# A change to a kernel

A Trainium2 kernel in raw Bass. Each change is traced through the code before it is run; then its result is given, and at the end why.

## The inputs

From the reference program:

~~~python
kernel_name = 'mk_audio_tower_d2_tok_audfeat768_r4_44afe1'
~~~

The reference program's inputs, by name, type and shape:

~~~text
x: float32 [64, 64, 192]
L0_tok_Wq: float32 [8, 16]
L0_tok_bq: float32 [8]
L0_tok_Wkv: float32 [16, 16]
L0_tok_bkv: float32 [8]
L0_attn_ln_w: float32 [192]
L0_attn_ln_b: float32 [192]
L0_attn_W_in: float32 [192, 1030]
L0_attn_conv_w: float32 [640, 1, 4]
L0_attn_conv_b: float32 [640]
L0_attn_A_log: float32 [6]
L0_attn_D: float32 [6]
L0_attn_dt_bias: float32 [6]
L0_attn_norm_w: float32 [384]
L0_attn_W_out: float32 [384, 192]
L0_ffn_w_fc: float32 [192, 6144]
L0_ffn_w_proj: float32 [6144, 192]
L0_ffn_w_gate: float32 [192, 8]
L1_attn_W_qkv: float32 [192, 576]
L1_attn_b_qkv: float32 [576]
L1_ffn_Wg: float32 [3, 192]
L1_ffn_W1: float32 [3, 192, 768]
L1_ffn_b1: float32 [3, 768]
L1_ffn_W2: float32 [3, 768, 192]
L1_ffn_b2: float32 [3, 192]
~~~

## The kernel

This version passes the check below. Parts that the changes do not touch are left out, as marked.

~~~python
from contextlib import ExitStack
from dataclasses import dataclass
from typing import Callable
import concourse.bass as bass
import math
import numpy as np
from concourse import mybir
F32 = mybir.dt.float32
BF16 = mybir.dt.bfloat16
F16 = mybir.dt.float16
F32R = mybir.dt.float32r
I32 = mybir.dt.int32
# ... lines 13 to 16 left out
P = 128
BLK = 32
D = 192
HD = 96
LEFT = D - 128
N_TOK = 2048
TILES = N_TOK // P
FR, FR2 = 16, 8
NH, HP = 6, 64
DI = NH * HP
# ... lines 27 to 30 left out
SB = 512
HID = 768
HC = HID // P
E1, E2 = 8, 3
# ... lines 35 to 38 left out
QKV = 3 * D + 1 + 2 * E2
# ... lines 40 to 43 left out
    decay = np.where(same32 & (diff >= 0), np.float32(0.99) ** np.maximum(diff, 0).astype(np.float32), 0) / np.sqrt(np.float32(D))
# ... lines 45 to 80 left out
        self.k, self.odd, self.i = k, odd, k * 2 + odd
def pipelined(eng, n, stages, depth, straight=False, steps=2):
    first = depth + 1
    first += (n - first) % steps
    def step(t, turn=0):
        for lag, stage in stages:
            i = t - lag
            if 0 <= i and (i < n or not isinstance(turn, int)):
                stage(Tile(turn * (steps // 2) + i // 2, i % 2))
    if straight or first >= n:
        for t in range(n + depth - 1):
            step(t)
        return
    for t in range(first):
        step(t)
    with eng.Fori(0, (n - first) // steps) as turn:
        for t in range(first, first + steps):
            step(t, turn)
    for t in range(n, n + depth - 1):
        step(t)
# ... lines 101 to 103 left out
def need_alone(eng, m, *counts):
    counts = [(sem, value if isinstance(value, int) else eng.snap(value)) for sem, value in counts]
    if not all(isinstance(value, int) for _, value in counts):
# ... lines 107 to 112 stand in the diff
def build(nc, dram):
    with ExitStack() as ctx:
        def sb(name, shape, dt=F32):
            return ctx.enter_context(nc.sbuf_tensor(name, shape, dt))
        m = Memory(nc, ctx, sb)
        ps = ctx.enter_context(nc.psum_tensor("psum", [P, 8, 512], F32))
        banks = [ps[:, n, :] for n in range(8)]
# ... lines 120 to 129 left out
        with ExitStack() as late:
            w = ExpertMemory(nc, late)
            with ExitStack() as first:
                w.hold_first(nc, first)
# ... lines 134 to 148 stand in the diff
        @block.sync
        def _(sp):
            run.sync(sp)
        @block.gpsimd
        def _(pool):
# ... lines 154 to 156 left out
        def _(pe):
# ... lines 158 to 160 left out
        def _(act):
# ... lines 162 to 164 left out
        def _(dve):
            routed.vector(dve)
            run.vector(dve)
class Memory:
    def __init__(self, nc, ctx, sb):
        table, at = constant_table()
        places, width = param_places()
# ... lines 172 to 185 left out
        self.w_qkv = sb("w_qkv", [HD + 1, 2, QKV])
# ... lines 187 to 197 left out
        self.score_slot = sb("score_by_slot", [P, T2])
        self.out_row = sb("out_row", [P, T2], U32)
# ... lines 200 to 204 left out
        self.w_qkv_loaded = ctx.enter_context(nc.semaphore("w_qkv_loaded"))
        self.qkv_zeroed = ctx.enter_context(nc.semaphore("qkv_zeroed"))
        self.wg_loaded = ctx.enter_context(nc.semaphore("wg_loaded"))
class Placed:
    def __init__(self, nc, at):
        self.nc, self.at = nc, at
    def __call__(self, name, shape, dt=F32):
        t = self.nc.alloc_sbuf_tensor_at(name, shape, dt, offset=self.at)
        self.at += -(-4 * math.prod(shape[1:]) // 32) * 32
        return t
STACK_LOADS = 4
E1_EARLY = 5
LOAD_AT = (4, 12, 20)
def load_stacked(sp, to, rows, n_exp, loaded):
    to = to.rearrange("p (e c h) -> p e c h", e=n_exp, c=2)
    rows = rows.rearrange("p (e c h) -> p e c h", e=n_exp, c=2)
    over = P - HD
    sp.dma_start(to[0:HD, :, 0, :], rows[:, :, 0, :]).then_inc(loaded, 16)
    sp.dma_start(to[HD:P, :, 0, :], rows[0:over, :, 1, :]).then_inc(loaded, 16)
    for top in (0, LEFT):
        sp.dma_start(to[top:top + LEFT, :, 1, :], rows[over:HD, :, 1, :]).then_inc(loaded, 16)
# ... lines 226 to 241 stand in the diff
        self.w1_high = place("w1_high", [P, E2 * 2 * HID], F32R)
        self.w2 = place("w2", [P, E2 * HC * D])
        self.b2 = place("b2", [P, E2 * D])
        self.b1 = place("b1_rows", [HD, per_part])
        self.b1_high = place("b1_high", [HD, per_part])
        self.b1_low = place("b1_low", [HD, per_part])
class SsmMemory:
    def __init__(self, nc, ctx):
        def sb(name, shape):
            return ctx.enter_context(nc.sbuf_tensor(name, shape, F32))
# ... lines 252 to 254 left out
    def hold_inputs(self, m):
        self.arena = m.w_fc_high
        split = 4 * N_TOK
        self.ut_parts = self.arena[0:HD + 1, 0:split].rearrange("p (w h n) -> p w h n", w=2, h=2)
        self.w_parts = self.arena[0:HD + 1, split:].rearrange("p (w h n) -> p w h n", w=2, h=2)
    def semaphore(self, name):
        self.semaphores.append(self.nc.alloc_semaphore(name))
        return self.semaphores[-1]
def merge_frames(nc, dram, m, s, banks):
    with ExitStack() as ctx:
        def sb(name, shape, dt=F32):
            return ctx.enter_context(nc.sbuf_tensor(name, shape, dt))
        def sem(name):
            return s.semaphore(name)
# ... lines 269 to 335 left out
                nc.tensor.transpose(ps_wv, wv_sel[:, :], c["ident"]).then_inc(wv_mm, 1)
# ... lines 337 to 357 left out
                    nc.tensor.transpose(ps_pt, pn[:, t.odd, :], c["ident"]).then_inc(pt_mm, 1)
# ... lines 359 to 389 left out
                        last = nc.tensor.transpose(ps_u[:, ch, :], u[:, t.odd, ch * HD:(ch + 1) * HD], c["ident"])
# ... lines 391 to 541 left out
def project_in(nc, dram, m, s, banks):
    with ExitStack() as ctx:
        def sb(name, shape, dt=F32):
            return ctx.enter_context(nc.sbuf_tensor(name, shape, dt))
        def sem(name):
            return s.semaphore(name)
# ... lines 548 to 555 left out
        proj, gate_out, tap3, taps, conv_silu = (sem(n) for n in ("projected", "gate_ready", "last_tap_done", "taps_done", "conv_ready"))
# ... lines 557 to 559 left out
        with nc.Block() as block:
            @block.tensor
            def _(pe):
                def superblock(j):
                    for kind, c, ch in chunks:
# ... lines 565 to 569 left out
                        for half, w, u in terms:
                            k = HD + 1 if half == 0 and u == 0 else HD
                            last = nc.tensor.matmul(bank_of[kind][c][:, :], s.w_parts[0:k, w, half, ch * P:(ch + 1) * P], s.ut_parts[0:k, u, half, bass.ds(j * SB, SB)],
                                                    start=(half, w, u) == terms[0], stop=(half, w, u) == terms[-1])
                        last.then_inc(proj, 1)
# ... lines 575 to 580 stand in the diff
                act.wait_ge(mag_done, 1)
                act.activation(ex[:, :], mag[:, :], ACT.Exp, scale=-1.0).then_inc(exp_done, 1)
                act.wait_ge(one_done, 1)
# ... lines 584 to 592 left out
                def silu(j, c):
                    act.wait_ge(taps, 3 * (5 * j + c + 1))
# ... lines 595 to 616 left out
            def _(dve):
# ... lines 618 to 647 left out
def state_space(nc, dram, m, s, ps):
    with ExitStack() as ctx:
        def sb(name, shape, dt=F32):
            return ctx.enter_context(nc.sbuf_tensor(name, shape, dt))
        def sem(name):
            return s.semaphore(name)
# ... lines 654 to 658 left out
        place = Placed(nc, m.parts_at + 4 * E1_EARLY * 2 * HID)
        mix = place("mix", [P, 2, NH, 4, BLK])
        xt = place("x_dt", [P, 2, DI])
# ... lines 662 to 691 left out
        with nc.Block() as block:
            @block.sync
            def _(sp):
# ... lines 695 to 697 left out
                def store(t):
                    sp.wait_ge(xf_done, t.i + 1)
                    sp.dma_start(dram["x1"][bass.ds(t.i * P, P), :], xf[:, t.odd, :]).then_inc(row_sent[t.odd], 16)
                pipelined(sp, TILES, [(8, store), (0, copy_tile)], 12)
                for sent in row_sent:
# ... lines 703 to 708 stand in the diff
                    pe.wait_ge(upto_done, t.i + 1)
                    need(pe, exp_done, t.i)
                    nc.tensor.matmul(ps_d, c["after"], a_upto[:, t.odd, :, :].rearrange("p h t -> p (h t)"), start=True, stop=True).then_inc(d_mm, 1)
# ... lines 712 to 716 left out
                        last = nc.tensor.transpose(ps_x[:, ch * P:(ch + 1) * P], xb[:, t.odd, ch, :], c["ident"])
# ... lines 718 to 735 left out
                    nc.tensor.matmul(ps_q[t.odd], sqs[:, t.odd, 1, :], c["ones"][:, 0:1], start=True, stop=True).then_inc(q_mm, 1)
                def turn(t):
# ... lines 738 to 740 left out
                        last = nc.tensor.transpose(ps_u[:, ch, :], xf[:, t.odd, ch * HD:(ch + 1) * HD], c["ident"])
# ... lines 742 to 769 left out
                def high_weights(t):
                    e = t.i - 6
                    if 0 <= e < E1_EARLY:
                        of_one = slice(e * 2 * HID, (e + 1) * 2 * HID)
                        act.activation(m.w_fc_high[:, of_one], m.w_fc[:, of_one], ACT.Identity).then_inc(m.w_fc_high_ready, 1)
# ... lines 775 to 876 left out
def pair_dispatch(nc, m, banks, w, ctx, room):
    def sb(name, shape, dt=F32):
        return ctx.enter_context(nc.sbuf_tensor(f"{name}_pairs", shape, dt))
    def sem(name):
        return ctx.enter_context(nc.semaphore(f"{name}_pairs"))
    c = m.c
    cols = 2 * TILES
    last = cols - 1
# ... lines 885 to 887 left out
    part = sb("tiles_part", [P, E1])
# ... lines 889 to 891 left out
    place = sb("places", [P, E1, cols])
# ... lines 893 to 901 left out
    zeroed, turned, one_hot_set, step, counted, gate_exp, in_tile_set, token_in_tile_set, row_set, in_row_set, far_squared, far_set, tokens_mm, tokens_set, experts_set = (sem(n) for n in (
        "zeroed", "narrow_constants", "one_hot_set", "step", "counted", "gate_exp", "in_tile_set", "token_in_tile_set", "row_set", "in_row_set", "squared", "last_rows_set",
        "tokens_product", "tokens_set", "experts_set"))
# ... lines 905 to 915 stand in the diff
                pe.wait_ge(far_set, 1)
            elif a % chunk == 0:
# ... lines 918 to 929 stand in the diff
                squared = act.activation(in_row[:, a, :], c["iota"], ACT.Square, bias=at[:, 2, a:a + 1])
            squared.then_inc(far_squared, 1)
# ... lines 932 to 942 stand in the diff
            done[0] += 1
            ins.then_inc(step, 1)
            dve.wait_ge(step, done[0])
        nc.vector.tensor_tensor(one_hot[:, :, :], m.pick[:, :].unsqueeze(1).to_broadcast([P, E1, cols]),
# ... lines 947 to 950 left out
        dve.wait_ge(zeroed, 2)
        nc.vector.tensor_tensor(own[:, :], run[:, 1:, last], run[:, 0:E1, last], ALU.subtract).then_inc(one_hot_set, 1)
# ... lines 953 to 987 left out
        nc.vector.tensor_scalar(m.expert1[:, :], expert_f[:, :], float(E1 - 1), None, ALU.min).then_inc(experts_set, 1)
        dve.wait_ge(gate_exp, 1)
        then(nc.vector.tensor_scalar(m.gate[:, :, 0], m.gate[:, :, 1], 1.0, None, ALU.add))
# ... lines 991 to 997 stand in the diff
        return ctx.enter_context(nc.semaphore(f"{name}_sequences"))
    c = m.c
    NS, UNITS = N_TOK // BLK, P // BLK
    col = sb("columns", [NS, 8])
    high, low_pick, slot, tile_part, tile, group, total, score = (col[:, n:n + 1] for n in range(8))
# ... lines 1003 to 1007 left out
    part = sb("tiles_part", [NS, 3, E2])
# ... lines 1009 to 1013 left out
    averaged, below, exp_done, zeroed, step, one_hot_set, counted, spread_set, spread_mm, tokens_set, experts_set, rows_set = (sem(n) for n in (
        "averaged", "below_best", "exp_ready", "zeroed", "step", "one_hot_set", "counted", "spread_set", "spread_product", "tokens_set", "experts_set", "rows_set"))
    ps_z, ps_before, ps_total = banks[0][0:NS, 0:E2], banks[1][0:NS, 0:E2], banks[2][0:NS, 0:E2]
    ps_row = banks[3][:, 0:3 * T2].rearrange("p (w t) -> p w t", w=3)
    def tensor(pe):
        of_seq = m.logits2[:, :].rearrange("p (s e) -> p s e", e=E2)
        for e in range(E2):
            last = nc.tensor.matmul(ps_z[:, e:e + 1], of_seq[:, :, e], c["ones"][:, 0:1], start=True, stop=True)
        last.then_inc(averaged, 1)
        pe.wait_ge(one_hot_set, 1)
        nc.tensor.matmul(ps_total, m.ones16[0:NS, 0:NS], one_hot[:, :], start=True, stop=True).then_inc(counted, 1)
# ... lines 1025 to 1030 stand in the diff
    def gpsimd(pool):
        nc.gpsimd.memset(tiles[:, 0:1], 0.0).then_inc(zeroed, 1)
    def vector(dve):
        done = [0]
        def then(ins):
            done[0] += 1
            ins.then_inc(step, 1)
            dve.wait_ge(step, done[0])
        dve.wait_ge(averaged, 1)
        then(nc.vector.reduce_max(high, ps_z, AX_X))
        nc.vector.tensor_scalar(less[:, 0, :], ps_z, high, None, ALU.subtract).then_inc(below, 1)
# ... lines 1042 to 1060 left out
        nc.vector.tensor_scalar(in_tile[:, 2, :], c["iota"][0:NS, 0:T2], tile, score, ALU.is_equal, ALU.mult).then_inc(spread_set, 1)
# ... lines 1062 to 1067 left out
        nc.vector.tensor_tensor(m.out_row[:, :], row_f[:, 1, :], row_f[:, 0, :], ALU.add)
        nc.vector.tensor_copy(m.score_slot[:, :], ps_row[:, 2, :]).then_inc(rows_set, 1)
        then(nc.vector.tensor_tensor(ended[:, :, :], c["iota"][0:NS, 0:T2].unsqueeze(2).to_broadcast([NS, T2, E2]),
# ... lines 1071 to 1078 stand in the diff
    terms = [(REST, HIGH, 0, P), (FIRST, LOW, 0, P), (ONES, LOW, 1, LEFT + 2) if biased else (STACK, LOW, 1, P), (FIRST, HIGH, 0, P), (STACK, HIGH, 1, P)]
    pieces = [(512, HID - 512), (0, 512)]
    at_once = 4
    def sb(name, shape, dt=F32):
        return ctx.enter_context(nc.sbuf_tensor(f"{name}_{tag}", shape, dt))
    def sem(name):
        return ctx.enter_context(nc.semaphore(f"{name}_{tag}"))
    c = m.c
    x = sb("rows_in", [P, 2, D + LEFT])
    xt = sb("rows_turned", [P, 2, 4, P], F32R)
# ... lines 1089 to 1091 left out
    warm = sb("gelu_warm", [P, 1])
# ... lines 1093 to 1095 left out
    if merge:
        h_rows, score_slot, out_row = merge
# ... lines 1098 to 1104 left out
    ps_t = [ps[:, 3, :], ps[:, 4, 0:256]]
# ... lines 1106 to 1125 left out
    def gpsimd(pool):
        def gather(t):
            need(pool, x_mm, t.i - 1)
            nc.gpsimd.indirect_dma_start(out=x[:, t.odd, 0:D], out_offset=None, in_=src,
                                         in_offset=bass.IndirectOffsetOnAxis(ap=tile_token[:, t.i:t.i + 1], axis=0)).then_inc(x_in[t.odd], 16)
            if merge:
                nc.gpsimd.indirect_dma_start(out=h[:, t.i, :], out_offset=None, in_=h_rows,
                                             in_offset=bass.IndirectOffsetOnAxis(ap=tile_token[:, t.i:t.i + 1], axis=0)).then_inc(x_in[t.odd], 16)
        def scatter(t):
            if t.i == 0:
                pool.wait_ge(routed.rows_set, 1)
# ... lines 1137 to 1139 left out
        pool.wait_ge(routed.tokens_set, 1)
        pipelined(pool, n_tiles, [(0, gather)] + ([(4, scatter)] if merge else []), 5 if merge else 1, straight=True)
    def tensor(pe):
# ... lines 1143 to 1148 stand in the diff
            need(pe, x_low, 2 * t.i)
            nc.tensor.transpose(ps_x[:, 0, :], x[:, t.odd, 0:P], c["ident"])
            nc.tensor.transpose(ps_x[:, 1, :], x[:, t.odd, P:2 * P], c["ident"]).then_inc(x_mm, 1)
        taken = {}
        def take_experts(first):
            some = range(first, min(first + at_once, n_tiles))
            _, values = nc.values_load_multi_w_load_instructions(tile_expert[0:1, some.start:some.stop], (mybir.EngineType.PE,), min_val=0, max_val=n_exp - 1,
                                                                   skip_runtime_bounds_check_because="the dispatch keeps it between 0 and the last expert")
# ... lines 1157 to 1165 stand in the diff
            for at, width in pieces:
                for x_part, w_part, block_of, k in terms:
                    last = nc.tensor.matmul(ps_h[t.odd][:, at:at + width], xt[0:k, t.odd, x_part, :],
                                            w_up[w_part][0:k, bass.ds((e * 2 + block_of) * HID + at, width)],
# ... lines 1170 to 1175 left out
                last = nc.tensor.transpose(ps_t[ch // 4][:, (ch % 4) * P:(ch % 4 + 1) * P], hid[:, t.odd, ch * P:(ch + 1) * P], c["ident"])
# ... lines 1177 to 1189 left out
        pipelined(pe, n_tiles, [(4, down), (3, turn_hidden), (2, up), (1, turn_rows)], 5, straight=True)
# ... lines 1191 to 1202 left out
        pipelined(act, n_tiles, [(2, activate), (1, take_rows)], 5, steps=4)
    def vector(dve):
        def low_weights(e):
            dve.wait_ge(m.w_fc_high_ready, e + 1)
            nc.vector.tensor_tensor(split.of_expert(m.w_fc_low, e), split.of_expert(m.w_fc, e), split.of_expert(m.w_fc_high, e), ALU.subtract).then_inc(split.low_ready, 1)
# ... lines 1208 to 1251 left out
def linear_attention(nc, dram, m, weights, ps):
    with ExitStack() as ctx:
        def sb(name, shape, dt=F32):
            return ctx.enter_context(nc.sbuf_tensor(name, shape, dt))
        def sem(name):
            return ctx.enter_context(nc.semaphore(name))
        c = m.c
        R, AHEAD, A_TO_B = D + 1, 4, 5
# ... lines 1260 to 1265 left out
        xn = sb("xn", [P, 2, D])
        xt = sb("rows_turned3", [HD + 1, 2, 2, P])
# ... lines 1268 to 1296 stand in the diff
            "folded_query_product", "value_product", "folded_query_out", "value_out", "gate_columns_out", "score2_product", "weights_ready", "attended2", "h4_ready",
            "sums_b", "mean_var_b", "shift_b", "xn_b_ready", "logits2_out"))
        def row(i):
            return m.h[:, i, 0:D]
        def of_expert(t, e):
            return t[:, e * 2 * HID:(e + 1) * 2 * HID]
        def slots(t):
            return slice(0 if t.i < TILES else 1, 2 if t.i >= A_TO_B else 1)
        with nc.Block() as block:
            @block.sync
            def _(sp):
                def store(t):
                    sp.wait_ge(xn_b, t.i + 1)
                    sp.dma_start(dram["x2"][t.i * P:(t.i + 1) * P, :], xn[:, t.odd, :]).then_inc(row_sent[t.odd], 16)
                def store_h(t):
                    sp.wait_ge(h4, t.i + 1)
                    sp.dma_start(dram["h4"][t.i * P:(t.i + 1) * P, :], row(t.i)).then_inc(h_sent, 16)
                over = HD // E2
                for e in range(E2):
                    bias = dram["w1"][HD:HD + 1, e * 2 * HID:e * 2 * HID + HID].rearrange("a (q j) -> (a q) j", q=over)
                    sp.dma_start(weights.b1[e * over:(e + 1) * over, :], bias).then_inc(b1_loaded, 16)
                def place_bias(t):
# ... lines 1319 to 1325 stand in the diff
                                             values[e * over:(e + 1) * over, :]).then_inc(b1_placed, 16)
                def load_next(t):
# ... lines 1328 to 1331 left out
                    if e < E2:
                        of_one = slice(e * HC * D, (e + 1) * HC * D)
                        sp.dma_start(weights.w2[:, of_one], dram["w2"][:, of_one]).then_inc(weights.w2_loaded, 16)
                    else:
                        sp.dma_start(weights.b2[:, :], dram["b2"].to_broadcast([P, E2 * D])).then_inc(weights.w2_loaded, 16)
# ... lines 1337 to 1342 left out
            def _(pool):
# ... lines 1344 to 1349 left out
                def roots(t):
# ... lines 1351 to 1353 left out
                    need(pool, h4, t.i - 7)
                    need(pool, xn_b, t.i - A_TO_B - 7)
                    need(pool, l_out, t.i - A_TO_B - 7)
                    nc.gpsimd.tensor_tensor(rstd[:, t.i % 8, at], ve[:, t.odd, at], c["minus_half"].to_broadcast([P, at.stop - at.start]), ALU.pow).then_inc(roots_done, 1)
# ... lines 1358 to 1382 stand in the diff
                def add_second(t):
                    dve.wait_ge(first_added, t.i + 1)
                    nc.vector.scalar_tensor_tensor(row(t.i), y[:, t.i % AHEAD, 1, :], m.gate[:, t.i, 1:2], row(t.i), ALU.mult, ALU.add).then_inc(h3, 1)
                def sum_a(t):
                    dve.wait_ge(h3, t.i + 1)
                    nc.vector.bn_stats(st[:, t.odd, 0, :], row(t.i)).then_inc(sums_a, 1)
                def moments_a(t):
# ... lines 1390 to 1392 left out
                def decay(t):
                    dve.wait_ge(s_mm, t.i + 1)
                    need(dve, o_mm, t.i - 1)
                    nc.vector.scalar_tensor_tensor(w[:, t.odd, :], ps_s, rstd[:, t.i % 8, 0:1], c["decay"], ALU.mult, ALU.mult).then_inc(w_out, 1)
                def residual(t):
                    dve.wait_ge(o_mm, t.i + 1)
                    dve.wait_ge(tail_out, t.i + 1)
                    nc.vector.scalar_tensor_tensor(m.h[:, t.i, 0:R + E2], ps_o, rstd[:, t.i % 8, 0:1], m.h[:, t.i, 0:R + E2], ALU.mult, ALU.add).then_inc(h4, 1)
                def sum_b(t):
                    dve.wait_ge(h4, t.i + 1)
                    nc.vector.bn_stats(st[:, t.odd, 1, :], row(t.i)).then_inc(sums_b, 1)
                def moments_b(t):
# ... lines 1405 to 1407 left out
                def set_shift(t):
                    dve.wait_ge(roots_done, t.i + A_TO_B + 1)
                    need(dve, xn_b, t.i - 1)
                    nc.vector.tensor_scalar(shift[:, t.odd:t.odd + 1], mv[:, 1 - t.odd, 1, 0:1], rstd[:, (t.i + A_TO_B) % 8, 1:2], -1.0, ALU.mult, ALU.mult).then_inc(shift_set, 1)
                def set_logits(t):
                    groups = P // BLK
# ... lines 1414 to 1424 stand in the diff
                        act.wait_ge(mv_a, t.i + 1)
                    if t.i >= A_TO_B:
                        act.wait_ge(mv_b, t.i - A_TO_B + 1)
                    need(act, roots_done, t.i - 1)
                    need(act, std_set, min(t.i - 1, TILES))
                    act.activation(ve[:, t.odd, at], mv[:, t.odd, at, 1], ACT.Identity, bias=c["eps"]).then_inc(eps_done, 1)
                def deviation(t):
                    if t.i < TILES:
                        act.wait_ge(roots_done, t.i + 1)
                        act.activation(m.h[:, t.i, D:D + 1], ve[:, t.odd, 0:1], ACT.Identity, scale=rstd[:, t.i % 8, 0:1]).then_inc(std_set, 1)
                def take_turned(t):
                    if t.i < TILES:
                        act.wait_ge(t_mm, t.i + 1)
                        need(act, s_mm, t.i - 1)
                        act.activation(xt[:, t.odd, :, :], ps_t, ACT.Identity).then_inc(t_out, 1)
                def take_products(t):
                    if t.i < TILES:
                        act.wait_ge(z_mm, t.i + 1)
                        act.activation(z[:, t.odd, :, :], ps_z[t.odd], ACT.Identity).then_inc(z_out, 1)
                        act.wait_ge(v_mm, t.i + 1)
                        need(act, o_mm, t.i - 1)
                        act.activation(v[:, t.odd, :], ps_v[t.odd][:, 0:R + E2], ACT.Identity, scale=rstd[:, t.i % 8, 0:1]).then_inc(v_out, 1)
                        act.activation(m.h[:, t.i, R:R + E2], ps_v[t.odd][:, R + E2:], ACT.Identity).then_inc(tail_out, 1)
                def norm_b(t):
                    if t.i >= A_TO_B:
                        i, odd = t.i - A_TO_B, 1 - t.odd
# ... lines 1451 to 1496 stand in the diff
                    for ch, cols in enumerate(chunk_cols):
# ... lines 1498 to 1511 stand in the diff
                        last = nc.tensor.matmul(ps_v[t.odd], xt[0:k, t.odd, ch, :], m.w_qkv[0:k, ch, 2 * D:], start=ch == 0, stop=ch == 1)
                    last.then_inc(v_mm, 1)
                def score(t):
# ... lines 1515 to 1519 left out
                def attend(t):
                    pe.wait_ge(w_out, t.i + 1)
# ... lines 1522 to 1528 stand in the diff
        return np.concatenate([a, np.zeros((P - a.shape[0], n), a.dtype)]) if a.shape[0] < P else a
    wkv = v["L0_tok_Wkv"]
    rows = {
# ... lines 1532 to 1559 left out
def kernel(**inputs):
# ... lines 1561 to 1564 left out
    dram = {n: nc.dram_tensor("in_" + n, a.shape, F32, kind="ExternalInput").ap() for n, a in arrays.items()}
    for n, shape in {**OUTPUTS, **DEBUG}.items():
        dram[n] = nc.dram_tensor(n, shape, F32, kind="ExternalOutput").ap()
    for n, shape in SCRATCH.items():
        dram[n] = nc.dram_tensor(n, shape, F32, kind="Internal").ap()
# ... lines 1570 to 1572 left out
~~~

## The check

Each version is built for the chip and then run in the instruction-level simulator with its race detector on. The run must end, and the outputs must be finite and agree with the reference within bounds. A version can fail by a data race, a semaphore race, a deadlock, NaN or inf, wrong values, a read of memory that it has not written, or a refusal by the build. The simulator fills memory that was never written with NaN and refuses most reads of bytes that still belong to an earlier tile. The race detector takes semaphore waits and drains, with what follows from them, as order. Queue order serves between TensorE's matmuls and transposes, except in the row-tile case below; on another engine it does not order a compute instruction's write after an earlier compute instruction's read, whatever the distance. It also counts as data races, when nothing orders them, two engines on one PSUM bank and 32-partition quadrant, reads included; two matmuls from different row tiles of one tiling mode into one bank and quadrant; and two Pool instructions in which different Q7 cores both read or both write the same 16 partitions, the cores being counted from each operand's start partition. A wait on an engine's compute instruction covers its earlier compute instructions. Most reads of SBUF or PSUM bytes last written under another tensor's name are refused, padding included.

## Change 1, to the kernel above

~~~diff
--- before.py
+++ after.py
@@ -107,6 +107,9 @@
         eng.wait_ge(m.loaded, 16)
     for sem, value in counts:
         need(eng, sem, value)
+def stay_busy(nc, m, to, count):
+    for _ in range(count):
+        nc.tensor.transpose(to, m.c["ident"], m.c["ident"])
 def after_first(eng, sem, turn, value):
     if not (isinstance(turn, int) and turn == 0):
         eng.wait_ge(sem, value)
@@ -134,15 +137,15 @@
                 room = first.enter_context(nc.sbuf_tensor("hidden_room_1", [P, 4 * HID], F32))
                 routed = pair_dispatch(nc, m, banks, w, first, room)
                 run = experts(nc, m, ps, 1, E1, T1, first, room, m.expert1, m.token1, routed, dram["x1"], dram["y1"], [m.w_fc_high, m.w_fc_low], w.w_proj, None,
-                              ACT.Gelu_apprx_tanh, (w.w_proj_loaded, 16), split=w, dram=dram)
+                              ACT.Gelu_apprx_tanh, (w.w_proj_loaded, 16), split=w, dram=dram, parts_ready=(w.low_ready, E1))
                 dispatch_and_run(nc, routed, run)
             w.hold_second(nc, late, m)
             linear_attention(nc, dram, m, w, ps)
             with ExitStack() as second:
                 room = second.enter_context(nc.sbuf_tensor("hidden_room_2", [P, 4 * HID], F32))
-                routed = sequence_dispatch(nc, m, banks, second)
+                routed = sequence_dispatch(nc, m, banks, w, second)
                 run = experts(nc, m, ps, 2, E2, T2, second, room, m.expert2, m.token2, routed, dram["x2"], dram["out"], [w.w1_high, w.w1_low], w.w2, w.b2,
-                              ACT.Gelu, (w.w2_loaded, 16 * (E2 + 1)), merge=(dram["h4"], m.score_slot, m.out_row))
+                              ACT.Gelu, (w.w2_loaded, 16 * (E2 + 1)), merge=(dram["h4"], m.score_slot, m.out_row), parts_ready=(w.w1_low_ready, 2 * E2))
                 dispatch_and_run(nc, routed, run)
 def dispatch_and_run(nc, routed, run):
     with nc.Block() as block:
@@ -226,16 +229,22 @@
 class ExpertMemory:
     def __init__(self, nc, ctx):
         self.w_proj = ctx.enter_context(nc.sbuf_tensor("w_proj", [P, E1 * HC * D], F32))
+        self.w1_at = -(-nc.sbuf_base // 32) * 32
         self.w1_low = ctx.enter_context(nc.sbuf_tensor("w1_low", [P, E2 * 2 * HID], F32R))
         self.w1 = self.w1_low[:, :].bitcast(F32)
         self.w_proj_loaded = ctx.enter_context(nc.semaphore("w_proj_loaded"))
         self.w1_loaded = ctx.enter_context(nc.semaphore("w1_loaded"))
         self.w2_loaded = ctx.enter_context(nc.semaphore("w2_loaded"))
+        self.w1_high_ready = ctx.enter_context(nc.semaphore("w1_high_ready"))
+        self.w1_low_ready = ctx.enter_context(nc.semaphore("w1_low_ready"))
     @staticmethod
     def of_expert(t, e):
         return t[:, e * 2 * HID:(e + 1) * 2 * HID]
     def hold_first(self, nc, ctx):
         self.low_ready = ctx.enter_context(nc.semaphore("w_fc_low_ready"))
+        place = Placed(nc, self.w1_at)
+        self.w_t = place("w_qkv_turned", [HD, 3, 2, D + 1])
+        self.centre = place("centring", [HD + 1, 2, D + 1])
     def hold_second(self, nc, ctx, m):
         place = Placed(nc, m.parts_at)
         per_part = E2 * HID // HD
@@ -575,6 +584,8 @@
                 superblock(0)
                 with pe.Fori(1, N_TOK // SB) as j:
                     superblock(j)
+                pe.wait_ge(taps, 3 * (5 * (N_TOK // SB - 1) + 1))
+                stay_busy(nc, m, banks[0][:, 0:P], 56)
             @block.scalar
             def _(act):
                 act.activation(e_a[:, :], p["A_log"], ACT.Exp).then_inc(ea_done, 1)
@@ -703,6 +714,7 @@
                     sp.wait_ge(sent, 16 * TILES // 2)
             @block.tensor
             def _(pe):
+                stay_busy(nc, m, ps[:, 7, 0:P], 8)
                 pe.wait_ge(wo_ready, 3)
                 pe.wait_ge(m.w_gate_loaded, 16)
                 def decay_and_bc(t):
@@ -905,11 +917,51 @@
     flat = "p e a -> p (e a)"
     ps_before, ps_total, ps_token = banks[0][:, 0:E1], banks[1][:, 0:E1], banks[2][:, 0:T1]
     chunk = 8
+    R = D + 1
+    chunk_rows, chunk_cols = (HD, R - HD), (slice(0, R - HD), slice(HD, R))
+    centre_set, diagonal_set, centre_ready, turned_mm, turned_out, values_mm, values_out, folded_mm, folded_out, gated_mm, gated_out = (sem(n) for n in (
+        "centring_set", "centring_diagonal_set", "centring_ready", "w_qkv_turned_mm", "w_qkv_turned_out", "values_centred_mm", "values_centred", "folded_mm", "folded", "value_gate_mm", "value_gate"))
+    two = "p (c n) -> p c n"
+    ps_wt = [banks[b][0:HD, 0:2 * R].rearrange(two, c=2) for b in (3, 4, 5)]
+    ps_cv = banks[6][0:HD + 1, 0:2 * (QKV - 2 * D)].rearrange(two, c=2)
+    ps_fold = banks[7][0:HD + 1, 0:2 * R].rearrange(two, c=2)
+    ps_vg = banks[7][0:HD + 1, 2 * R:2 * R + 2 * E2].rearrange(two, c=2)
+    def centre_and_turn(pe, n):
+        for ch in range(2):
+            d = slice(n * D + ch * HD, n * D + (ch + 1) * HD)
+            for part, k in enumerate(chunk_rows):
+                last = nc.tensor.matmul(ps_wt[n][:, ch, :], m.w_qkv[0:k, part, d], w.centre[0:k, part, :], start=part == 0, stop=part == 1)
+        last.then_inc(turned_mm, 1)
+    def centre_values(pe):
+        for part, cols_of in enumerate(chunk_cols):
+            for ch, k in enumerate(chunk_rows):
+                last = nc.tensor.matmul(ps_cv[:, part, :], w.centre[0:k, ch, cols_of], m.w_qkv[0:k, ch, 2 * D:], start=ch == 0, stop=ch == 1)
+        last.then_inc(values_mm, 1)
+    def fold(pe):
+        pe.wait_ge(turned_out, 2)
+        for part, cols_of in enumerate(chunk_cols):
+            for ch in range(2):
+                last = nc.tensor.matmul(ps_fold[:, part, :], w.w_t[:, 0, ch, cols_of], w.w_t[:, 1, ch, :], start=ch == 0, stop=ch == 1)
+        last.then_inc(folded_mm, 1)
+        pe.wait_ge(turned_out, 3)
+        pe.wait_ge(values_out, 1)
+        for part, cols_of in enumerate(chunk_cols):
+            for ch in range(2):
+                last = nc.tensor.matmul(ps_vg[:, part, :], w.w_t[:, 2, ch, cols_of], m.w_qkv[0:HD, ch, 3 * D + 1 + E2:], start=ch == 0, stop=ch == 1)
+        last.then_inc(gated_mm, 1)
     def tensor(pe):
+        pe.wait_ge(centre_ready, 1)
+        pe.wait_ge(m.w_qkv_loaded, 16 * 6)
+        pe.wait_ge(m.wg_loaded, 16)
+        pe.wait_ge(m.qkv_zeroed, 2)
+        centre_and_turn(pe, 0)
+        centre_and_turn(pe, 1)
         pe.wait_ge(turned, 2)
         pe.wait_ge(one_hot_set, 1)
         nc.tensor.matmul(ps_total, m.ones16[:, :], own[:, :], start=True, stop=True).then_inc(counted, 1)
         nc.tensor.matmul(ps_before, m.before16[:, :], own[:, :], start=True, stop=True).then_inc(counted, 1)
+        centre_and_turn(pe, 2)
+        centre_values(pe)
         pe.wait_ge(token_in_tile_set, 1)
         for a in range(cols):
             if a == cols - chunk:
@@ -918,12 +970,18 @@
                 pe.wait_ge(in_row_set, a // chunk + 1)
             done = nc.tensor.matmul(ps_token, in_row[:, a, :], token_in_tile[:, a, :], start=a == 0, stop=a == cols - 1)
         done.then_inc(tokens_mm, 1)
+        fold(pe)
+        pe.wait_ge(folded_out, 1)
+        pe.wait_ge(gated_out, 1)
     def scalar(act):
         act.activation(m.ones16[:, :], c["ones"], ACT.Identity).then_inc(turned, 1)
         act.activation(m.before16[:, :], c["before"], ACT.Identity).then_inc(turned, 1)
         act.activation(minus_iota[:, :], c["iota"], ACT.Identity, scale=-1.0).then_inc(turned, 1)
         act.wait_ge(step, 1)
         act.activation(m.gate[:, :, 1], m.gate[:, :, 1], ACT.Exp).then_inc(gate_exp, 1)
+        for n in range(2):
+            act.wait_ge(turned_mm, n + 1)
+            act.activation(w.w_t[:, n, :, :], ps_wt[n], ACT.Identity).then_inc(turned_out, 1)
         def mark_last_rows():
             act.wait_ge(row_set, 1)
             for a in range(cols - chunk, cols):
@@ -932,11 +990,29 @@
             act.wait_ge(far_squared, 1)
             act.activation(in_row[:, cols - chunk:, :], in_row[:, cols - chunk:, :], ACT.Relu, bias=1.0, scale=-1.0).then_inc(far_set, 1)
         mark_last_rows()
+        act.wait_ge(turned_mm, 3)
+        act.activation(w.w_t[:, 2, :, :], ps_wt[2], ACT.Identity).then_inc(turned_out, 1)
+        act.wait_ge(values_mm, 1)
+        act.activation(m.w_qkv[:, :, 2 * D:], ps_cv, ACT.Identity).then_inc(values_out, 1)
         for e in range(E1_EARLY, E1):
             act.activation(w.of_expert(m.w_fc_high, e), w.of_expert(m.w_fc, e), ACT.Identity).then_inc(m.w_fc_high_ready, 1)
+        act.wait_ge(folded_mm, 1)
+        act.activation(m.w_qkv[:, :, 0:R], ps_fold, ACT.Identity).then_inc(folded_out, 1)
+        act.wait_ge(gated_mm, 1)
+        act.activation(m.w_qkv[:, :, 3 * D + 1:3 * D + 1 + E2], ps_vg, ACT.Identity).then_inc(gated_out, 1)
     def gpsimd(pool):
         nc.gpsimd.memset(run[:, 0, last:], 0.0).then_inc(zeroed, 1)
         nc.gpsimd.memset(tiles[:, 0:1], 0.0).then_inc(zeroed, 1)
+        nc.gpsimd.memset(w.centre[:, :, 0:D], -1.0 / D).then_inc(centre_set, 1)
+        nc.gpsimd.memset(w.centre[:, :, D:R], 0.0).then_inc(centre_set, 1)
+        pool.wait_ge(zeroed, 2)
+        pool.wait_ge(centre_set, 2)
+        nc.gpsimd.memset(w.centre[HD:HD + 1, :, :], 0.0).then_inc(diagonal_set, 1)
+        for ch in range(2):
+            nc.gpsimd.tensor_scalar(w.centre[0:HD, ch, ch * HD:(ch + 1) * HD], c["ident"][0:HD, 0:HD], 1.0 / D, None, ALU.subtract).then_inc(diagonal_set, 1)
+        pool.wait_ge(diagonal_set, 3)
+        nc.gpsimd.memset(w.centre[HD:HD + 1, 1, D:R], 1.0).then_inc(centre_ready, 1)
+        pool.wait_ge(centre_ready, 1)
     def vector(dve):
         done = [0]
         def then(ins):
@@ -991,7 +1067,7 @@
         then(nc.vector.reciprocal(m.gate[:, :, 0], m.gate[:, :, 0]))
         then(nc.vector.tensor_tensor(m.gate[:, :, 1], m.gate[:, :, 1], m.gate[:, :, 0], ALU.mult))
     return Stage(tensor, scalar, gpsimd, vector, tokens_set=tokens_set, experts_set=experts_set)
-def sequence_dispatch(nc, m, banks, ctx):
+def sequence_dispatch(nc, m, banks, w, ctx):
     def sb(name, shape, dt=F32):
         return ctx.enter_context(nc.sbuf_tensor(f"{name}_sequences", shape, dt))
     def sem(name):
@@ -1025,6 +1101,7 @@
         nc.tensor.matmul(ps_before, m.before16[0:NS, 0:NS], one_hot[:, :], start=True, stop=True).then_inc(counted, 1)
         pe.wait_ge(spread_set, 4)
         nc.tensor.matmul(banks[3][:, 0:3 * T2], in_group[:, :], in_tile[:, :, :].rearrange("p w t -> p (w t)"), start=True, stop=True).then_inc(spread_mm, 1)
+        stay_busy(nc, m, banks[4][:, 0:P], 7)
     def scalar(act):
         act.wait_ge(below, 1)
         act.activation(less[:, 1, :], less[:, 0, :], ACT.Exp, accum_out=total).then_inc(exp_done, 1)
@@ -1071,8 +1148,12 @@
                                      ends[:, 1:].unsqueeze(1).to_broadcast([NS, T2, E2]), ALU.is_ge))
         then(nc.vector.reduce_sum(expert_f[:, :], ended[:, :, :], AX_X))
         nc.vector.tensor_scalar(m.expert2[0:NS, :], expert_f[:, :], float(E2 - 1), None, ALU.min).then_inc(experts_set, 1)
+        for e in range(E2):
+            low_part, high_part, whole = (w.of_expert(t, e).rearrange("p (c h) -> p c h", c=2) for t in (w.w1_low, w.w1_high, w.w1))
+            for block, k in ((0, P), (1, LEFT)):
+                nc.vector.tensor_tensor(low_part[0:k, block, :], whole[0:k, block, :], high_part[0:k, block, :], ALU.subtract).then_inc(w.w1_low_ready, 1)
     return Stage(tensor, scalar, gpsimd, vector, tokens_set=tokens_set, experts_set=experts_set, rows_set=rows_set)
-def experts(nc, m, ps, tag, n_exp, n_tiles, ctx, room, tile_expert, tile_token, routed, src, dst, w_up, w_down, b_down, gelu, down_loaded, merge=None, split=None, dram=None):
+def experts(nc, m, ps, tag, n_exp, n_tiles, ctx, room, tile_expert, tile_token, routed, src, dst, w_up, w_down, b_down, gelu, down_loaded, merge=None, split=None, dram=None, parts_ready=None):
     HIGH, LOW = 0, 1
     FIRST, STACK, REST, ONES = 0, 1, 2, 3
     biased = b_down is not None
@@ -1143,6 +1224,8 @@
         if biased:
             pe.wait_ge(ones_set, 2)
         pe.wait_ge(routed.experts_set, 1)
+        if merge:
+            stay_busy(nc, m, ps_t[0][:, 0:P], 13)
         def turn_rows(t):
             pe.wait_ge(x_twice, t.i + 1)
             need(pe, x_out, x_outs * t.i)
@@ -1157,9 +1240,14 @@
             taken.update(zip(some, values))
         take_experts(0)
         def up(t):
-            if split and isinstance(t.i, int) and t.i == 0:
-                pe.wait_ge(split.low_ready, n_exp)
+            if t.i == 0:
+                for done in (n_exp // 2, n_exp * 3 // 4) if split else ():
+                    pe.wait_ge(split.low_ready, done)
+                    stay_busy(nc, m, ps_t[0][:, 0:P], 14)
+                pe.wait_ge(*parts_ready)
             e = taken[t.i]
+            if merge and isinstance(t.i, int) and t.i == 0:
+                stay_busy(nc, m, ps_t[0][:, 0:P], 5)
             pe.wait_ge(x_out, x_outs * (t.i + 1))
             pe.wait_ge(x_low, 2 * (t.i + 1))
             need(pe, act_done, t.i - 1)
@@ -1268,29 +1356,16 @@
         z = sb("folded_queries", [HD + 1, 2, 2, P])
         v = sb("v_rows", [P, 2, R + E2])
         w = sb("weights_t", [P, 2, P])
-        w_t = sb("w_qkv_turned", [HD, 3, 2, R])
-        fold = sb("w_qk_folded", [HD + 1, 2, R])
-        warm = sb("exp_warm", [P, 1])
-        n_half = QKV // 2 + 1
-        halves = (slice(0, n_half), slice(n_half, QKV))
         chunk_rows = (HD, HD + 1)
         chunk_cols = (slice(0, HD + 1), slice(HD, R))
         ps_t = ps[0:HD + 1, 0, 0:2 * P].rearrange("p (c t) -> p c t", c=2)
         ps_z = [ps[0:HD + 1, b, 0:2 * P].rearrange("p (c t) -> p c t", c=2) for b in (1, 5)]
         ps_v = [ps[:, b, 0:R + 2 * E2] for b in (2, 6)]
         ps_s, ps_o = ps[:, 3, 0:P], ps[:, 4, 0:R + E2]
-        ps_mean = [ps[0:HD, b, 0:n_half] for b in (1, 2)]
-        ps_wt = [ps[0:HD, b, 0:2 * R].rearrange("p (c n) -> p c n", c=2) for b in (5, 6, 7)]
-        ps_fold = ps[0:HD + 1, 3, 0:2 * R].rearrange("p (c n) -> p c n", c=2)
-        ps_vg = ps[0:HD + 1, 4, 0:2 * E2].rearrange("p (c e) -> p c e", c=2)
         y_in = [sem(f"expert_rows_{n}") for n in range(AHEAD)]
-        w1_high_ready, w1_low_ready, b1_loaded, b1_high_ready, h_sent = sem("w1_high_ready"), sem("w1_low_ready"), sem("b1_loaded"), sem("b1_high_ready"), sem("h4_sent")
-        b1_placed = sem("b1_placed")
-        b1_low_ready = sem("b1_low_ready")
+        b1_loaded, b1_high_ready, b1_low_ready, b1_placed, h_sent = (sem(n) for n in ("b1_loaded", "b1_high_ready", "b1_low_ready", "b1_placed", "h4_sent"))
         bias_rows = weights.w1_low[LEFT:LEFT + 2, :].rearrange("p (e c h) -> p e c h", e=E2, c=2)
         row_sent = [sem("xn_b_sent_even"), sem("xn_b_sent_odd")]
-        mean_mm, centred, wt_mm, wt_out, fold_mm, fold_out, vg_out = (sem(n) for n in (
-            "column_mean_product", "weights_centred", "w_qkv_turned_mm", "w_qkv_turned_out", "fold_product", "fold_out", "value_gate_out"))
         (first_added, h3, sums_a, mv_a, eps_done, roots_done, std_set, t_mm, t_out, z_mm, v_mm, z_out, v_out, tail_out, s_mm, w_out, o_mm, h4,
          sums_b, mv_b, shift_set, xn_b, l_out) = (sem(n) for n in (
             "first_expert_added", "h3_ready", "sums_a", "mean_var_a", "var_eps_ab", "roots_ab", "deviation_set", "rows_turned3_mm", "rows_turned3_out",
@@ -1319,7 +1394,7 @@
                     if t.i == 2:
                         sp.wait_ge(b1_high_ready, 1)
                         sp.wait_ge(b1_low_ready, 1)
-                        sp.wait_ge(w1_low_ready, E2)
+                        sp.wait_ge(weights.w1_high_ready, E2)
                         for e in range(E2):
                             for at, values in ((0, weights.b1_high), (1, weights.b1_low)):
                                 sp.dma_start(bias_rows[at:at + 1, e, 1, :].rearrange("p (q j) -> p q j", q=over).bitcast(F32),
@@ -1358,25 +1433,10 @@
                 pipelined(pool, TILES + A_TO_B, [(0, gather), (3, roots)], 4, straight=True)
             @block.vector
             def _(dve):
-                dve.wait_ge(m.wg_loaded, 16)
-                for n, half in enumerate(halves):
-                    dve.wait_ge(mean_mm, n + 1)
-                    width = half.stop - half.start
-                    nc.vector.scalar_tensor_tensor(m.w_qkv[0:HD, :, half], ps_mean[n][:, 0:width].unsqueeze(1).to_broadcast([HD, 2, width]), -1.0 / D,
-                                                   m.w_qkv[0:HD, :, half], ALU.mult, ALU.add).then_inc(centred, 1)
-                def take_value_gate(t):
+                def low_bias(t):
                     if t.i == 0:
-                        dve.wait_ge(fold_mm, 2)
-                        for ch, k in enumerate(chunk_rows):
-                            nc.vector.tensor_copy(m.w_qkv[0:k, ch, 3 * D + 1:3 * D + 1 + E2], ps_vg[0:k, ch, :]).then_inc(vg_out, 1)
-                def low_weights(t):
-                    e = t.i
-                    if e == E2:
                         dve.wait_ge(b1_high_ready, 1)
                         nc.vector.tensor_tensor(weights.b1_low[:, :].bitcast(F32R), weights.b1[:, :], weights.b1_high[:, :], ALU.subtract).then_inc(b1_low_ready, 1)
-                    if e < E2:
-                        dve.wait_ge(w1_high_ready, e + 1)
-                        nc.vector.tensor_tensor(of_expert(weights.w1_low, e), of_expert(weights.w1, e), of_expert(weights.w1_high, e), ALU.subtract).then_inc(w1_low_ready, 1)
                 def add_first(t):
                     dve.wait_ge(y_in[t.i % AHEAD], 32 * (t.i // AHEAD + 1))
                     nc.vector.scalar_tensor_tensor(row(t.i), y[:, t.i % AHEAD, 0, :], m.gate[:, t.i, 0:1], row(t.i), ALU.mult, ALU.add).then_inc(first_added, 1)
@@ -1414,11 +1474,10 @@
                     nc.vector.scalar_tensor_tensor(m.logits2[:, t.i * groups * E2:(t.i + 1) * groups * E2].rearrange("p (g e) -> p g e", e=E2),
                                                    m.h[:, t.i, R:R + E2].unsqueeze(1).to_broadcast([P, groups, E2]), rstd[:, (t.i + A_TO_B) % 8, 1:2],
                                                    c["group_mean"].unsqueeze(2).to_broadcast([P, groups, E2]), ALU.mult, ALU.mult).then_inc(l_out, 1)
-                pipelined(dve, TILES, [(8, set_shift), (8, set_logits), (2, add_first), (6, decay), (2, add_second), (7, residual), (2, sum_a), (7, sum_b), (2, moments_a),
-                                       (7, moments_b), (2, take_value_gate), (4, low_weights)], 10, straight=True)
+                pipelined(dve, TILES, [(9, set_shift), (9, set_logits), (2, add_first), (6, decay), (2, add_second), (7, residual), (2, sum_a), (7, sum_b), (2, moments_a),
+                                       (7, moments_b), (3, low_bias)], 10, straight=True)
             @block.scalar
             def _(act):
-                act.activation(warm[:, :], c["ones"][:, 0:1], ACT.Exp)
                 def with_eps(t):
                     at = slots(t)
                     if t.i < TILES:
@@ -1451,46 +1510,15 @@
                         act.wait_ge(shift_set, i + 1)
                         need(act, row_sent[odd], 16 * (i // 2))
                         act.activation(xn[:, odd, :], row(i), ACT.Identity, bias=shift[:, odd:odd + 1], scale=rstd[:, t.i % 8, 1:2]).then_inc(xn_b, 1)
-                def high_weights(t):
-                    if t.i == 0:
-                        act.wait_ge(weights.w1_loaded, 16 * STACK_LOADS * E2)
-                    if t.i < E2:
-                        act.activation(of_expert(weights.w1_high, t.i), of_expert(weights.w1, t.i), ACT.Identity).then_inc(w1_high_ready, 1)
-                    if t.i == E2:
-                        act.wait_ge(b1_loaded, 16 * E2)
-                        act.activation(weights.b1_high[:, :].bitcast(F32R), weights.b1[:, :], ACT.Identity).then_inc(b1_high_ready, 1)
-                for n in range(3):
-                    act.wait_ge(wt_mm, n + 1)
-                    act.activation(w_t[:, n, :, :], ps_wt[n], ACT.Identity).then_inc(wt_out, 1)
-                act.wait_ge(fold_mm, 1)
-                act.activation(fold[:, :, :], ps_fold, ACT.Identity).then_inc(fold_out, 1)
-                pipelined(act, TILES + A_TO_B, [(3, with_eps), (4, take_turned), (5, take_products), (3, deviation), (4, norm_b), (3, high_weights)], 5, straight=True)
+                act.wait_ge(b1_loaded, 16 * E2)
+                act.activation(weights.b1_high[:, :].bitcast(F32R), weights.b1[:, :], ACT.Identity).then_inc(b1_high_ready, 1)
+                act.wait_ge(weights.w1_loaded, 16 * STACK_LOADS * E2)
+                for e in range(E2):
+                    act.activation(of_expert(weights.w1_high, e), of_expert(weights.w1, e), ACT.Identity).then_inc(weights.w1_high_ready, 1)
+                pipelined(act, TILES + A_TO_B, [(5, take_products), (3, with_eps), (4, take_turned), (4, norm_b), (3, deviation)], 6, straight=True)
             @block.tensor
             def _(pe):
-                pe.wait_ge(m.w_qkv_loaded, 16 * 6)
-                pe.wait_ge(m.wg_loaded, 16)
-                pe.wait_ge(m.qkv_zeroed, 2)
-                for n, half in enumerate(halves):
-                    for ch in range(2):
-                        last = nc.tensor.matmul(ps_mean[n][:, 0:half.stop - half.start], c["ones"][0:HD, 0:HD], m.w_qkv[0:HD, ch, half], start=ch == 0, stop=ch == 1)
-                    last.then_inc(mean_mm, 1)
-                pe.wait_ge(centred, 2)
-                for n in range(3):
-                    for ch in range(2):
-                        d = slice(n * D + ch * HD, n * D + (ch + 1) * HD)
-                        nc.tensor.transpose(ps_wt[n][:, ch, 0:HD], m.w_qkv[0:HD, 0, d], c["ident"][0:HD, 0:HD])
-                        last = nc.tensor.transpose(ps_wt[n][:, ch, HD:R], m.w_qkv[0:HD + 1, 1, d], c["ident"][0:HD + 1, 0:HD + 1])
-                    last.then_inc(wt_mm, 1)
-                pe.wait_ge(wt_out, 2)
-                for part in range(2):
-                    for ch in range(2):
-                        last = nc.tensor.matmul(ps_fold[:, part, :], w_t[:, 0, ch, chunk_cols[part]], w_t[:, 1, ch, :], start=ch == 0, stop=ch == 1)
-                last.then_inc(fold_mm, 1)
-                pe.wait_ge(wt_out, 3)
-                for part in range(2):
-                    for ch in range(2):
-                        last = nc.tensor.matmul(ps_vg[:, part, :], w_t[:, 2, ch, chunk_cols[part]], m.w_qkv[0:HD, ch, 3 * D + 1 + E2:], start=ch == 0, stop=ch == 1)
-                last.then_inc(fold_mm, 1)
+                stay_busy(nc, m, ps[:, 7, 0:P], 28)
                 def turn(t):
                     pe.wait_ge(std_set, t.i + 1)
                     need(pe, t_out, t.i)
@@ -1498,14 +1526,11 @@
                         last = nc.tensor.transpose(ps_t[:, ch, :], m.h[:, t.i, cols], c["ident"])
                     last.then_inc(t_mm, 1)
                 def project(t):
-                    if t.i == 0:
-                        pe.wait_ge(fold_out, 1)
-                        pe.wait_ge(vg_out, 2)
                     pe.wait_ge(t_out, t.i + 1)
                     need(pe, z_out, t.i - 1)
                     for part in range(2):
                         for ch, k in enumerate(chunk_rows):
-                            last = nc.tensor.matmul(ps_z[t.odd][:, part, :], fold[0:k, ch, chunk_cols[part]], xt[0:k, t.odd, ch, :], start=ch == 0, stop=ch == 1)
+                            last = nc.tensor.matmul(ps_z[t.odd][:, part, :], m.w_qkv[0:k, ch, chunk_cols[part]], xt[0:k, t.odd, ch, :], start=ch == 0, stop=ch == 1)
                     last.then_inc(z_mm, 1)
                     need(pe, tail_out, t.i - 1)
                     for ch, k in enumerate(chunk_rows):
@@ -1522,7 +1547,7 @@
                     pe.wait_ge(v_out, t.i + 1)
                     need(pe, h4, t.i)
                     nc.tensor.matmul(ps_o, w[:, t.odd, :], v[:, t.odd, :], start=True, stop=True).then_inc(o_mm, 1)
-                pipelined(pe, TILES, [(4, turn), (7, attend), (6, score), (5, project)], 8, straight=True)
+                pipelined(pe, TILES, [(5, project), (6, score), (7, attend), (4, turn)], 8, straight=True)
 def host_layout(v):
     def chunks(a, n):
         a = np.asarray(a).reshape(n, -1).T
~~~

### Trace

1. Hunks in order.
- `stay_busy`: PE transposes of `ident` into a given PSUM slice, no semaphore.
- `build`: passes `parts_ready` (`w.low_ready`, 8; `w.w1_low_ready`, 6), and `w` to `sequence_dispatch`.
- `ExpertMemory`: `w1_at`, semaphores `w1_high_ready`, `w1_low_ready`; `w_t` [96,3,2,193] and `centre` [97,2,193] placed at `w1_at`.
- `project_in`: 56 transposes into bank 0 after `taps` >= 48.
- `state_space`: 8 transposes into bank 7.
- `pair_dispatch`: centring and folding through banks 3 to 7, eleven semaphores, ACT writes into `m.w_qkv`, Pool builds `centre`.
- `sequence_dispatch`: 7 transposes into bank 4; DVE computes `w1_low` per block.
- `experts`: transposes into `ps_t[0]` (bank 3); new waits in `up`.
- `linear_attention`: centring and folding removed, `high_weights` hoisted, bias wait moved to `w1_high_ready`, stage lists reordered, 28 transposes into bank 7.

2. `project_in`, bank 0. `taps` counts 3 per conv chunk and 5 chunks per superblock, as `3 * (5 * j + c + 1)` shows. With 4 superblocks, 3·(15+1) = 48 marks chunk 0 of j = 3 as consumed. The mapping `bank_of` is left out, so whether bank 0 is that chunk's bank cannot be shown.

3. `state_space`, bank 7. The transposes precede every wait, and later PE writes follow in matmul order. The banks of `ps_d`, `ps_x` and `ps_u` are left out. In `linear_attention` the printed banks are 0 to 6, which leaves bank 7 to PE alone.

4. Aliasing at `w1_at`. `w_t` takes 3·2·193·4 = 4632 bytes, rounded to 4640. `centre` takes 1544, rounded to 1568. The sum 6208 lies inside `w1_low`, 3·2·768·4 = 18432 bytes. The loads of `w1` into those bytes are left out (`split=w, dram=dram` suggests the first `experts` stage). PE ends `pair_dispatch` with `pe.wait_ge(folded_out, 1)` and `pe.wait_ge(gated_out, 1)`; whether the loads wait on later PE work is not printed.

5. Pool and `centre`. The two memsets cover 97 partitions, all 193 columns, both chunks. `pool.wait_ge(centre_set, 2)` orders them before the row-96 memset and the diagonals. The two diagonal `tensor_scalar` instructions start at partition 0 for input and output, so core k serves the same partitions in both. The row-96 memset starts at partition 96, so core 0 writes in the group of partitions 96 to 111, a group the diagonals (0 to 95) never touch. `pool.wait_ge(diagonal_set, 3)` precedes the second row-96 write, and `pool.wait_ge(centre_ready, 1)` precedes later Pool work. PE reads after `centre_ready` >= 1.

6. `m.w_qkv` in `pair_dispatch`. QKV = 576+1+6 = 583; `ps_cv` is 2·199 = 398 columns, `ps_fold` 386 and `ps_vg` 386..392, all under 512. ACT overwrites `[:, :, 384:]` after `values_mm` >= 1, which covers `centre_and_turn(pe, 2)` and `centre_values`. It overwrites `0:193` after `folded_mm`. Columns 577..580 are written after `gated_mm`, while `fold` read 580..583 after `values_out`. Each overwrite follows its readers.
`centre_values` reads `m.w_qkv[0:97, 1, 384:]`, the extent the old `ps_v` matmul read, except that columns 577..580 were then written by `take_value_gate`. The removed DVE centring read rows 0..95 of them; row 96 of chunk 1 depends on the `qkv_zeroed` memsets, which are left out.

7. Bank 7 in `fold`. Can PE and ACT meet there? PE issues the `ps_fold` group with `last.then_inc(folded_mm, 1)`, waits for `turned_out` >= 3 and `values_out` >= 1, then writes `ps_vg` into bank 7, partitions 0 to 96. ACT's order is: `turned_out` third increment, `values_out`, three `w_fc_high` activations, then `act.wait_ge(folded_mm, 1)` and the read of `ps_fold` from bank 7, partitions 0 to 96.
Both of PE's waits are met by ACT instructions issued before that read. ACT's read waits only on `folded_mm`, which is incremented before the `ps_vg` matmuls. `pe.wait_ge(folded_out, 1)` stands in `tensor` after `fold(pe)` returns, so after those matmuls. The Trainium skill, "PSUM — Partial Sum Buffer", states that two engines on one bank and quadrant collide even at disjoint columns. The removed code kept these in banks 3 and 4. No wait orders the `ps_vg` write against the `ps_fold` read in either direction, on any schedule: a bank conflict in all four quadrants.

8. Bank 3 in the first `experts`. ACT read `ps_wt[0]` there; PE's wait on `gated_out`, a later ACT instruction, covers it before the transposes in `up`.

9. Bank 3 in the second `experts`. `stay_busy(nc, m, ps_t[0][:, 0:P], 13)` follows `pe.wait_ge(routed.experts_set, 1)`. DVE reads `ps_row` in bank 3 with the `rows_set` copy, which precedes the `experts_set` instruction on DVE, so that wait covers it. Bank 4 in `sequence_dispatch` is unused by the printed `ps_z`, `ps_before`, `ps_total`, `ps_row`.

10. `w1_low`. DVE now skips rows 64.. of block 1, where `bias_rows` (rows 64, 65) land. `place_bias` waits on `w1_high_ready` >= 3, so ACT's reads of `w1` precede the overwrite. The subtraction runs in a later block than `w1_high`. It makes 2·3 = 6 increments, matching `2 * E2`. The term `(ONES, LOW, 1, LEFT + 2)` reads rows 0..65: 0..63 from DVE, 64..65 from the DMA. Inputs of each subtraction start at partition 0.

11. Reordered stages. PE step s runs project(s−5), score(s−6), attend(s−7), turn(s−4). For tile 0: turn at step 4, ACT `take_turned(0)` at step 4, project at PE step 5, `take_products(0)` first in ACT step 5. At ACT step s, `take_products(s−5)` needs `o_mm` >= s−6, that is attend(s−7), issued in PE step s after score(s−6), which needs `z_out` from ACT step s−1. `attend(s−7)` needs `decay(s−7)` from DVE step s−1. `norm_b(s−4)` needs `set_shift(s−9)`, first in DVE step s, which needs roots(s−4) from `with_eps(s−4)` of ACT step s−1. No cycle appears for s = 9 or the middle. Last trips: DVE runs t up to 16+10−2 = 24, reaching `set_shift(15)`; ACT runs to 25, covering `norm_b(20)` at 24; PE runs to 22, attend(15).

12. Weighing. The bank 7 conflict of step 7 is printed in full and holds on every schedule, since the order is missing from the semaphore graph. The earlier places (banks 0 and 7 in steps 2 and 3, row 96 in step 6) rest on omitted lines and show no fault; the aliasing of step 4 would come later. The forecast is that the build succeeds and the race detector reports PE's `ps_vg` matmuls against ACT's read of `ps_fold` in bank 7.

Verdict before the run: it fails with a data race (chance of passing: 5 in 100).

### Result

The version failed with a data race.

~~~text
PsumBankConflict: PSUM bank conflict (core 0): Activation READ(psum) and the earlier PE WRITE(psum) both use PSUM bank 7, partitions 0-31, and nothing orders them: the earlier instruction is PE instruction #961 and engine Activation is only synchronized with PE instructions through #957.
Prior Instruction I-4237 :  PE Matmult out=[dt.float32@psum_set+3973:[[4096, 97], [1, 3]]] in=[dt.float32@w_qkv_set+1163:[[1166, 96], [1, 3]], dt.float32@w_qkv_turned_3897_set+1061:[[1158, 96], [1, 97]]] start_tensor_calc=False stop_tensor_calc=True tile_size=(128, 128) tile_position=(0, 0)  update:S[value_gate_mm_pairs]++1
Current Instruction I-8987 : ACT Activation wait:S[folded_mm_pairs]>=1 out=[dt.float32@w_qkv_set:[[1166, 97], [583, 2], [1, 193]]] in=[dt.float32@psum_set+3584:[[4096, 97], [1, 386]], 0, 1, 0] func=ActivationFunctionType.Identity  update:S[folded_pairs]++1
~~~

## Trying a fix

Step 7 found it: PE #961, the `ps_vg` matmul, against ACT's `ps_fold` read in bank 7, ordered only through PE #957. The two products need separate banks. Bank 3 suits: `turned_out` >= 3 covers ACT's `ps_wt[0]` read, and no wait is added to PE.

~~~diff
--- before.py
+++ after.py
@@ -926,5 +926,5 @@
     ps_cv = banks[6][0:HD + 1, 0:2 * (QKV - 2 * D)].rearrange(two, c=2)
     ps_fold = banks[7][0:HD + 1, 0:2 * R].rearrange(two, c=2)
-    ps_vg = banks[7][0:HD + 1, 2 * R:2 * R + 2 * E2].rearrange(two, c=2)
+    ps_vg = banks[3][0:HD + 1, 0:2 * E2].rearrange(two, c=2)
     def centre_and_turn(pe, n):
         for ch in range(2):
~~~

PE writes `ps_vg` to bank 3 only after `turned_out` >= 3. ACT's read there follows `gated_mm`, and PE waits for `gated_out` before the expert stage reuses the bank. In `pair_dispatch` bank 7 then holds only `ps_fold`. The six columns fit and need no SBUF. The remaining risk is a fault hidden so far, likely in the left-out `w1` loads over `w_t` and `centre`, or in a left-out bank user; a pass is more likely than not. Chance of passing: 77 in 100.

The patched version passed the check.

The pass confirms that the shared bank 7 was the fault and that `ps_vg` in `banks[3]` meets no race in the simulator; the patched version was not run on a chip. The patch cures the fault and gives up nothing of the change. The forecast's doubt about the `w1` loads guessed at left-out lines. Another place to mend was `fold`: a wait on `folded_out` before the `ps_vg` matmuls, at the cost of their overlap with the ACT work before it.

## Why change 1 failed

The rule comes from the Trainium skill, "PSUM — Partial Sum Buffer": two engines may not use one bank and quadrant unordered, even at disjoint columns. Before the change, separate banks for the two products protected these lines, with no wait needed. On a chip an overlap in time would raise `PSUM_COLLISION` and could give the reader wrong data; not run.

The trace in hindsight. Step 7 decided it, and it holds. Steps 2, 3, 4 and the row-96 remark of step 6 rested on left-out lines. The patched version keeps the transposes into banks 0 and 7, the placement at `w1_at`, the read of row 96 and the reordered stages, so those doubts are settled for the simulator; the chip is not run.

To carry over. When a change packs two matmul outputs into one PSUM bank and they share a 32-partition quadrant, check that the read of the first by another engine is ordered after the last matmul of the second, or that the second's matmuls are ordered after that read. A wait on the read that TensorE reaches only after both groups does not order the second group against it.
